# A change to a kernel

A Trainium2 kernel in raw Bass. Each change is traced through the code before it is run; then its result is given, and at the end why.

## The inputs

From the reference program:

~~~python
kernel_name = 'mk_adj_preln_d1_adj_r2_ff9b28'
_drawn_inputs = setup_inputs
def setup_inputs(seed: int=0):
    np.random.seed(seed)
    _w = jnp.asarray
    def _rec_inputs():
        import jax
        import jax.numpy as jnp
        _gk = jax.random.key(seed)
        x = -0.0005963 + 1.001 * jax.random.normal(jax.random.fold_in(_gk, 1), (2048, 256), jnp.float32)
        _w = (1.0 + jnp.arange(2048, dtype=jnp.float32)) ** (-0.5)
        _w = _w / _w.mean()
        _pij = jnp.clip(0.0078125 * _w[:, None] * _w[None, :], 0.0, 1.0)
        _a = jax.random.uniform(jax.random.fold_in(_gk, 2), (2048, 2048)) < _pij
        _af = _a.astype(jnp.float32)
        adj = _af
        return (x, adj)
    x, adj = _rec_inputs()
    def _L0_gnn_setup():
        import jax, jax.numpy as jnp
        import numpy as np
        N = 3072
        D_IN = 256
        D_OUT = 256
        DENSITY = 0.005
        key = jax.random.key(seed)
        ks = jax.random.split(key, 12)
        x = jax.random.normal(ks[0], (N, D_IN), dtype=jnp.float32)
        adj_a = (jax.random.uniform(ks[1], (N, N)) < DENSITY).astype(jnp.float32)
        adj_b = (jax.random.uniform(ks[2], (N, N)) < DENSITY).astype(jnp.float32)
        W_sa = jax.random.normal(ks[3], (D_IN, D_OUT), dtype=jnp.float32) * (1.414 / np.sqrt(D_IN + D_OUT))
        a_sa = jax.random.normal(ks[4], (1, 2 * D_OUT), dtype=jnp.float32) * (1.414 / np.sqrt(1 + 2 * D_OUT))
        stdv = 1.0 / np.sqrt(D_OUT)
        W_gcnb = jax.random.uniform(ks[5], (D_IN, D_OUT), minval=-stdv, maxval=stdv, dtype=jnp.float32)
        b_gcnb = jax.random.uniform(ks[6], (D_OUT,), minval=-stdv, maxval=stdv, dtype=jnp.float32)
        s = 1.0 / np.sqrt(2 * D_IN)
        Wa = jax.random.uniform(ks[7], (1, 2 * D_IN), minval=-s, maxval=s, dtype=jnp.float32)
        ba = jax.random.uniform(ks[8], (1,), minval=-s, maxval=s, dtype=jnp.float32)
        Wb = jax.random.uniform(ks[9], (1, 2 * D_IN), minval=-s, maxval=s, dtype=jnp.float32)
        bb = jax.random.uniform(ks[10], (1,), minval=-s, maxval=s, dtype=jnp.float32)
        return {'x': x, 'adj_a': adj_a, 'adj_b': adj_b, 'W_sa': W_sa, 'a_sa': a_sa, 'W_gcnb': W_gcnb, 'b_gcnb': b_gcnb, 'Wa': Wa, 'ba': ba, 'Wb': Wb, 'bb': bb}
    _L0_gnn_all = _L0_gnn_setup()
    _L0_gnn_in = {k: v for k, v in _L0_gnn_all.items() if k in ('W_sa', 'a_sa', 'W_gcnb', 'b_gcnb', 'Wa', 'ba', 'Wb', 'bb')}
    del _L0_gnn_all
    return {'x': x, 'adj': adj, 'L0_gnn_W_sa': _L0_gnn_in['W_sa'], 'L0_gnn_a_sa': _L0_gnn_in['a_sa'], 'L0_gnn_W_gcnb': _L0_gnn_in['W_gcnb'], 'L0_gnn_b_gcnb': _L0_gnn_in['b_gcnb'], 'L0_gnn_Wa': _L0_gnn_in['Wa'], 'L0_gnn_ba': _L0_gnn_in['ba'], 'L0_gnn_Wb': _L0_gnn_in['Wb'], 'L0_gnn_bb': _L0_gnn_in['bb']}
def setup_inputs(seed=0):
    import zlib
    import numpy as np
    out = dict(_drawn_inputs(seed))
    spreads = {}
    factors = {'L0_gnn_W_sa': 2.942, 'L0_gnn_a_sa': 8.0, 'L0_gnn_b_gcnb': 23.426, 'L0_gnn_Wa': 4.262}
    for name, (base, spread) in spreads.items():
        noise = np.random.default_rng([zlib.crc32(name.encode()), seed]).standard_normal(out[name].shape)
        drawn = base * np.exp(spread * noise) if base else spread * noise
        out[name] = jnp.asarray(drawn.astype(out[name].dtype))
    for name, factor in factors.items():
        out[name] = (out[name] * factor).astype(out[name].dtype)
    return out
~~~

## The kernel

This version passes the check below.

~~~python
from contextlib import ExitStack
import math
import concourse.bass as bass
from concourse import mybir
F32 = mybir.dt.float32
F16 = mybir.dt.float16
I32 = mybir.dt.int32
ALU = mybir.AluOpType
ACT = mybir.ActivationFunctionType
P = 128
N = 2048
D = 256
NT = N // P
KT = D // P
GT = 4
NG = NT // GT
CW = 256
NCH = N // CW
TPC = CW // P
NP = NT // 2
HALF = NP // 2
RING = 4
LAG = 2
BANK = 512
WB = 3
H0_SCALE = 2.0 ** 11
W_SCALE = 2.0 ** 5
PROD = H0_SCALE * W_SCALE
MV_SCALE = 2.0 ** 4
E_SCALE = 2.0 ** 15
FAR = 60000.0
LN_EPS = 1e-5
SUM_EPS = 1e-5
SLOPE = 0.01
MAGIC = float(0x5f3759df)
SL, SR, UA, UB, CA, CB = range(6)
NX = 6
C_AVEC, C_GATE, C_BAB, C_BIAS = 0, 4, 12, 14
C_WT = C_BIAS + D
C_END = C_WT + KT * D
def build(nc, x, adj_t, weights, consts, out):
    with ExitStack() as ctx:
        def sb(name, shape, dt):
            return ctx.enter_context(nc.sbuf_tensor(name, shape, dt))
        def sem(name):
            return ctx.enter_context(nc.semaphore(name))
        ps = ctx.enter_context(nc.psum_tensor("ps", [P, 8, BANK], F32))
        w_sb = sb("w_sb", [P, KT, 2, D], F32)
        c_sb = sb("c_sb", [P, C_END], F32)
        w_hi = sb("w_hi", [P, KT, 2, D], F16)
        w_lo = sb("w_lo", [P, KT, 2, D], F16)
        wx = sb("wx", [P, KT, NX], F32)
        wx_hi = sb("wx_hi", [P, KT, NX], F16)
        wx_lo = sb("wx_lo", [P, KT, NX], F16)
        ident = sb("ident", [P, P], F32)
        log_e = sb("log_e", [P, 1], F32)
        x_sb = sb("x_sb", [P, NT, D], F32)
        stats = sb("stats", [P, NT, 6], F32)
        mean_var = sb("mean_var", [P, NT, 2], F32)
        var_s = sb("var_s", [P, NT], F32)
        half_bits = sb("half_bits", [P, NT], F32)
        guess = sb("guess", [P, NT], F32)
        shift = sb("shift", [P, NT], F32)
        ratio = sb("ratio", [P, NT], F32)
        newton = sb("newton", [P, NT], F32)
        corr = sb("corr", [P, NT], F32)
        xn = sb("xn", [P, 2, GT, D], F32)
        h0t_hi = sb("h0t_hi", [P, KT, N], F16)
        h0t_lo = sb("h0t_lo", [P, KT, N], F16)
        mv_hi = sb("mv_hi", [P, NT, 2, D + 2], F16)
        mv_lo = sb("mv_lo", [P, NT, 2, D + 2], F16)
        exs = sb("exs", [P, NT, NX], F32)
        factor_r = sb("factor_r", [P, NT], F32)
        factor_l = sb("factor_l", [P, NT], F32)
        scale_a = sb("scale_a", [P, NT], F32)
        scale_b = sb("scale_b", [P, NT], F32)
        columns = sb("columns", [P, NT, 3], F32)
        eps_col = sb("eps_col", [P, NT], F32)
        gate_c = sb("gate_c", [P, NT, 2], F32)
        sl_row = sb("sl_row", [P, N], F32)
        adj16 = sb("adj16", [P, 2, NT, CW], F16)
        far = sb("far", [P, 2, 2 * HALF, CW], F16)
        e_raw = sb("e_raw", [P, RING, 2, CW], F32)
        e_hi = sb("e_hi", [P, NT, CW], F16)
        e_lo = sb("e_lo", [P, NT, CW], F16)
        gate_in = sb("gate_in", [P, 2, TPC, 2], F32)
        gate_t = sb("gate_t", [P, 2, TPC, 2], F32)
        gate_b = sb("gate_b", [P, 2, TPC], F32)
        den = sb("den", [P, 2, TPC], F32)
        rden = sb("rden", [P, 2, TPC], F32)
        weight_a = sb("weight_a", [P, 2, TPC], F32)
        part_b = sb("part_b", [P, TPC, D], F32)
        gated_b = sb("gated_b", [P, 2, TPC, D], F32)
        logit = sb("logit", [P, TPC, D], F32)
        res = sb("res", [P, 2, TPC, D], F32)
        w_landed = sem("w_landed")
        c_landed = sem("c_landed")
        x_landed = [sem(f"x_landed{g}") for g in range(NG)]
        adj_landed = [[sem(f"adj_landed{s}{h}") for h in range(2)] for s in range(2)]
        ident_ready = sem("ident_ready")
        consts_ready = sem("consts_ready")
        wl_product = sem("wl_product")
        wx_scaled = sem("wx_scaled")
        wx_high = sem("wx_high")
        wx_ready = sem("wx_ready")
        w_high = sem("w_high")
        w_ready = sem("w_ready")
        stats_done = sem("stats_done")
        moments_done = sem("moments_done")
        var_scaled = sem("var_scaled")
        bits_halved = sem("bits_halved")
        guess_ready = sem("guess_ready")
        shift_ready = sem("shift_ready")
        newton_step = sem("newton_step")
        corr_ready = sem("corr_ready")
        normed = sem("normed")
        last_normed = sem("last_normed")
        xh_ready = sem("xh_ready")
        turned = sem("turned")
        h0t_high = sem("h0t_high")
        h0t_ready = sem("h0t_ready")
        narrow_product = sem("narrow_product")
        exs_ready = sem("exs_ready")
        factors_done = sem("factors_done")
        scales_ready = sem("scales_ready")
        columns_scaled = sem("columns_scaled")
        columns_high = sem("columns_high")
        narrow_ready = sem("narrow_ready")
        sl_turned = sem("sl_turned")
        sl_ready = sem("sl_ready")
        wide_product = sem("wide_product")
        wide_high = sem("wide_high")
        wide_ready = sem("wide_ready")
        far_ready = sem("far_ready")
        z_done = sem("z_done")
        exp_done = sem("exp_done")
        e_high = sem("e_high")
        e_ready = sem("e_ready")
        pair_used = sem("pair_used")
        b_done = sem("b_done")
        last_tile_done = sem("last_tile_done")
        gate_arg = sem("gate_arg")
        b_read = sem("b_read")
        gate_tanh = sem("gate_tanh")
        gate_b_done = sem("gate_b_done")
        b_gated = sem("b_gated")
        den_done = sem("den_done")
        rden_done = sem("rden_done")
        weight_done = sem("weight_done")
        a_read = sem("a_read")
        tanh_done = sem("tanh_done")
        res_ready = sem("res_ready")
        res_free = [sem(f"res_free{s}") for s in range(2)]
        wt_sb = c_sb[:, C_WT:C_END].rearrange("p (k d) -> p k d", k=KT)
        def t_bank(g, k):
            return ps[:, 2 * (g % 2) + k, :]
        def wide_bank(t):
            return ps[:, 4 + t % WB, :].rearrange("p (m d) -> p m d", m=2)
        narrow_bank = ps[:, 7, 0:8 * NT].rearrange("p (t n) -> p t n", n=8)
        wl_bank = ps[:, 7, 8 * NT:8 * NT + 2 * KT].rearrange("p (k n) -> p k n", k=KT)
        def a_bank(s, q):
            return ps[:, 4 * s + q, 0:D + 1]
        def b_bank(s, q):
            return ps[:, 4 * s + TPC + q, 0:D + 2]
        last_halves = (slice(D // 2, D), slice(0, D // 2))
        last_banks = (4 + TPC - 1, TPC - 1)
        block = ctx.enter_context(nc.Block())
        @block.sync
        def _(sp):
            for g in range(NG):
                sp.dma_start(x_sb[:, g * GT:(g + 1) * GT, :], x[:, g * GT:(g + 1) * GT, :]).then_inc(x_landed[g], 16)
            with sp.Fori(0, NCH // 2 - 1) as r:
                for s in range(2):
                    c = r * 2 + s
                    sp.wait_ge(res_ready, c + 1)
                    sp.dma_start(out[:, bass.ds(c * TPC, TPC), :], res[:, s, :, :]).then_inc(res_free[s], 16)
            sp.wait_ge(res_ready, NCH - 1)
            sp.dma_start(out[:, NT - 2 * TPC:NT - TPC, :], res[:, 0, :, :]).then_inc(res_free[0], 16)
            sp.wait_ge(res_ready, NCH)
            sp.dma_start(out[:, NT - 2, :], res[:, 1, 0, :]).then_inc(res_free[1], 16)
            for k, cols in enumerate(last_halves):
                sp.wait_ge(res_ready, NCH + 1 + k)
                sp.dma_start(out[:, NT - 1, cols], res[:, 1, 1, cols]).then_inc(res_free[1], 16)
            sp.wait_ge(res_free[0], 16 + 16 * (NCH // 2))
            sp.wait_ge(res_free[1], 16 + 16 * (NCH // 2 + 2))
        @block.gpsimd
        def _(pool):
            def load_adj(s, c):
                for half in range(2):
                    js = slice(half * NT // 2, (half + 1) * NT // 2)
                    pool.dma_start(adj16[:, s, js, :], adj_t[bass.ds(c, 1), :, js, :])\
                        .then_inc(adj_landed[s][half], 16)
            def correct(g):
                ts = slice(g * GT, (g + 1) * GT)
                u, n, y = ratio[:, ts], newton[:, ts], corr[:, ts]
                step = g * 11
                pool.wait_ge(guess_ready, g + 1)
                pool.tensor_tensor(n, guess[:, ts], guess[:, ts], ALU.mult).then_inc(newton_step, 1)
                pool.wait_ge(newton_step, step + 1)
                pool.tensor_tensor(u, n, var_s[:, ts], ALU.mult).then_inc(newton_step, 1)
                pool.wait_ge(newton_step, step + 2)
                pool.tensor_scalar(y, u, -0.5, 1.5, ALU.mult, ALU.add).then_inc(newton_step, 1)
                for i in range(2):
                    step = g * 11 + 3 + 4 * i
                    pool.wait_ge(newton_step, step)
                    pool.tensor_tensor(n, y, y, ALU.mult).then_inc(newton_step, 1)
                    pool.wait_ge(newton_step, step + 1)
                    pool.tensor_tensor(n, n, u, ALU.mult).then_inc(newton_step, 1)
                    pool.wait_ge(newton_step, step + 2)
                    pool.tensor_scalar(n, n, -0.5, 1.5, ALU.mult, ALU.add).then_inc(newton_step, 1)
                    pool.wait_ge(newton_step, step + 3)
                    pool.tensor_tensor(y, y, n, ALU.mult).then_inc(newton_step, 1)
                pool.wait_ge(newton_step, g * 11 + 11)
                pool.tensor_scalar(scale_b[:, ts], y, MV_SCALE / PROD, None, ALU.mult).then_inc(corr_ready, 1)
            pool.memset(ident[:, :], 0.0).then_inc(ident_ready, 1)
            pool.wait_ge(ident_ready, 1)
            pool.affine_select(out=ident[:, :], in_=ident[:, :], compare_op=ALU.not_equal, fill=1.0,
                               base=0, pattern=[[-1, P]], channel_multiplier=1).then_inc(ident_ready, 1)
            pool.wait_ge(c_landed, 16)
            pool.tensor_scalar(wx[:, :, UA:UA + 4], c_sb[:, C_GATE:C_GATE + 4 * KT].rearrange("p (k n) -> p k n", k=KT),
                               W_SCALE, None, ALU.mult).then_inc(wx_scaled, 1)
            pool.wait_ge(wx_scaled, 2)
            pool.tensor_copy(wx_hi[:, :, :], wx[:, :, :]).then_inc(wx_high, 1)
            pool.wait_ge(wx_high, 1)
            pool.tensor_tensor(wx_lo[:, :, :], wx[:, :, :], wx_hi[:, :, :], ALU.subtract).then_inc(wx_ready, 1)
            correct(0)
            correct(1)
            pool.wait_ge(x_landed[NG - 1], 16)
            load_adj(0, 0)
            correct(2)
            load_adj(1, 1)
            correct(3)
            pool.wait_ge(factors_done, NG)
            pool.tensor_scalar(columns[:, :, 0], factor_r[:, :], MV_SCALE, None, ALU.mult)
            pool.tensor_scalar(columns[:, :, 1:3], exs[:, :, UA:UA + 2], MV_SCALE, None, ALU.mult).then_inc(columns_scaled, 1)
            pool.tensor_scalar(eps_col[:, :], factor_l[:, :], SUM_EPS * E_SCALE * MV_SCALE, None, ALU.mult)
            for m in range(2):
                pool.tensor_scalar(gate_c[:, :, m], exs[:, :, CA + m], c_sb[:, C_BAB + m:C_BAB + m + 1], None, ALU.add)
            pool.wait_ge(columns_scaled, 1)
            pool.tensor_copy(mv_hi[:, :, 0, D], columns[:, :, 0])
            pool.tensor_copy(mv_hi[:, :, 1, D:D + 2], columns[:, :, 1:3]).then_inc(columns_high, 1)
            pool.wait_ge(columns_high, 1)
            pool.tensor_tensor(mv_lo[:, :, 0, D], columns[:, :, 0], mv_hi[:, :, 0, D], ALU.subtract)
            pool.tensor_tensor(mv_lo[:, :, 1, D:D + 2], columns[:, :, 1:3], mv_hi[:, :, 1, D:D + 2], ALU.subtract)\
                .then_inc(narrow_ready, 1)
            for g in range(NG):
                if g < NG - 1:
                    pool.wait_ge(normed, (g + 1) * GT)
                else:
                    pool.wait_ge(last_normed, GT)
                xs = x_sb[:, g * GT:(g + 1) * GT, :]
                pool.tensor_scalar(xs, xs, 0.5, None, ALU.add).then_inc(xh_ready, 1)
            with pool.Fori(0, NCH // 2 - 1) as r:
                for s in range(2):
                    c = r * 2 + s
                    pool.wait_ge(b_done, (c + 1) * TPC)
                    pool.wait_ge(far_ready, (c + 1) * 2)
                    load_adj(s, c + 2)
        def dve_far(dve, c, s, half, landed):
            dve.wait_ge(adj_landed[s][half], landed)
            if not isinstance(c, int) or c >= 1:
                dve.wait_ge(z_done, c * NP - NP + (half + 1) * HALF)
            js = slice(half * 2 * HALF, (half + 1) * 2 * HALF)
            dve.tensor_scalar(far[:, half, :, :], adj16[:, s, js, :], -FAR, FAR, ALU.mult, ALU.add)\
                .then_inc(far_ready, 1)
        def dve_z(dve, c, p):
            if not isinstance(c, int) or c * NP + p >= RING:
                dve.wait_ge(e_ready, c * NP + p - RING + 1)
            for u in range(2):
                j = 2 * p + u
                ins = dve.scalar_tensor_tensor(out=e_raw[:, p % RING, u, :], in0=sl_row[:, bass.ds(c * CW, CW)],
                                               scalar=exs[:, j, SR:SR + 1], in1=far[:, p // HALF, j % (2 * HALF), :],
                                               op0=ALU.add, op1=ALU.max)
            ins.then_inc(z_done, 1)
        def act_exp(act, p, n):
            act.wait_ge(z_done, n + 1)
            act.activation(e_raw[:, p % RING, :, :], e_raw[:, p % RING, :, :], ACT.Exp,
                           bias=log_e[:, 0:1], scale=SLOPE - 1.0).then_inc(exp_done, 1)
        def act_high(act, p, n):
            if not isinstance(n, int) or n >= NP:
                act.wait_ge(pair_used, n - NP + 1)
            act.wait_ge(exp_done, n + 1)
            act.activation(e_hi[:, 2 * p:2 * p + 2, :], e_raw[:, p % RING, :, :], ACT.Copy).then_inc(e_high, 1)
        def dve_low(dve, p, n):
            dve.wait_ge(e_high, n + 1)
            dve.tensor_tensor(e_lo[:, 2 * p:2 * p + 2, :], e_raw[:, p % RING, :, :],
                              e_hi[:, 2 * p:2 * p + 2, :], ALU.subtract).then_inc(e_ready, 1)
        def dve_part_b(dve, c, s):
            dve.wait_ge(b_done, c * TPC + TPC)
            bank = ps[:, 4 * s + TPC:4 * s + 2 * TPC, :]
            dve.scalar_tensor_tensor(out=gate_in[:, s, :, :], in0=bank[:, :, D:D + 2], scalar=1.0 / MV_SCALE,
                                     in1=gate_c[:, bass.ds(c * TPC, TPC), :], op0=ALU.mult, op1=ALU.add).then_inc(gate_arg, 1)
            if not isinstance(c, int) or c >= 1:
                dve.wait_ge(b_gated, c * TPC)
            bias = c_sb[:, C_BIAS:C_BIAS + D].rearrange("p (o d) -> p o d", o=1).broadcast_to([P, TPC, D])
            dve.scalar_tensor_tensor(out=part_b[:, :, :], in0=bank[:, :, 0:D], scalar=1.0 / MV_SCALE,
                                     in1=bias, op0=ALU.mult, op1=ALU.add).then_inc(b_read, 1)
        def act_gates(act, c, s):
            act.wait_ge(gate_arg, c + 1)
            act.activation(gate_t[:, s, :, :], gate_in[:, s, :, :], ACT.Tanh, scale=0.5).then_inc(gate_tanh, 1)
        def dve_gate_b(dve, c, s):
            dve.wait_ge(gate_tanh, c + 1)
            dve.tensor_scalar(gate_b[:, s, :], gate_t[:, s, :, 1], 1.0, None, ALU.add).then_inc(gate_b_done, 1)
        def act_gated_b(act, c, s):
            act.wait_ge(b_read, c + 2)
            act.wait_ge(gate_b_done, c + 1)
            for q in range(TPC):
                act.activation(gated_b[:, s, q, :], part_b[:, q, :], ACT.Copy, scale=gate_b[:, s, q:q + 1]).then_inc(b_gated, 1)
        def dve_den(dve, c, s, q, nq, n):
            if nq == TPC:
                dve.wait_ge(pair_used, (c + 1) * NP)
            else:
                dve.wait_ge(last_tile_done, q + 1)
            dve.tensor_tensor(den[:, s, q:q + nq], ps[:, 4 * s + q:4 * s + q + nq, D], eps_col[:, bass.ds(c * TPC + q, nq)],
                              ALU.add).then_inc(den_done, 1)
        def dve_rden(dve, s, q, nq, n):
            dve.wait_ge(den_done, n + 1)
            dve.reciprocal(rden[:, s, q:q + nq], den[:, s, q:q + nq]).then_inc(rden_done, 1)
        def dve_weight_a(dve, c, s, q, nq, n):
            dve.wait_ge(rden_done, n + 1)
            dve.wait_ge(gate_tanh, c + 1)
            dve.scalar_tensor_tensor(out=weight_a[:, s, q:q + nq], in0=gate_t[:, s, q:q + nq, 0], scalar=1.0,
                                     in1=rden[:, s, q:q + nq], op0=ALU.add, op1=ALU.mult).then_inc(weight_done, 1)
        def dve_logit(dve, c, s, q, nq, n):
            dve.wait_ge(weight_done, n + 1)
            for qq in range(q, q + nq):
                dve.wait_ge(b_gated, c * TPC + qq + 1)
                ins = dve.scalar_tensor_tensor(out=logit[:, qq, :], in0=a_bank(s, qq)[:, 0:D], scalar=weight_a[:, s, qq:qq + 1],
                                               in1=gated_b[:, s, qq, :], op0=ALU.mult, op1=ALU.add)
            ins.then_inc(a_read, 1)
        def dve_logit_half(dve, bank, cols, done):
            dve.wait_ge(weight_done, NCH + 1)
            dve.wait_ge(b_gated, NT)
            dve.wait_ge(last_tile_done, done)
            dve.scalar_tensor_tensor(out=logit[:, TPC - 1, cols], in0=bank[:, cols], scalar=weight_a[:, 1, TPC - 1:TPC],
                                     in1=gated_b[:, 1, TPC - 1, cols], op0=ALU.mult, op1=ALU.add).then_inc(a_read, 1)
        def act_tanh(act, q, nq, n, cols=slice(0, D)):
            act.wait_ge(a_read, n + 2)
            act.activation(logit[:, q:q + nq, cols], logit[:, q:q + nq, cols], ACT.Tanh, scale=0.25).then_inc(tanh_done, 1)
        def dve_result(dve, c, s, q, nq, n, stores, cols=slice(0, D)):
            dve.wait_ge(tanh_done, n + 1)
            dve.wait_ge(res_free[s], 16 * stores + 16)
            dve.scalar_tensor_tensor(out=res[:, s, q:q + nq, cols], in0=logit[:, q:q + nq, cols], scalar=0.5,
                                     in1=x_sb[:, bass.ds(c * TPC + q, nq), cols], op0=ALU.mult, op1=ALU.add).then_inc(res_ready, 1)
        @block.scalar
        def _(act):
            act.dma_start(c_sb[:, :], consts).then_inc(c_landed, 16)
            act.dma_start(w_sb[:, :, :, :], weights).then_inc(w_landed, 16)
            def norm(g):
                act.wait_ge(shift_ready, g + 1)
                if g >= 2:
                    act.wait_ge(turned, g - 1)
                for t in range(g * GT, (g + 1) * GT):
                    act.activation(xn[:, g % 2, t % GT, :], x_sb[:, t, :], ACT.Identity, bias=shift[:, t:t + 1],
                                   scale=guess[:, t:t + 1]).then_inc(normed, 1)
            def relu_high(g):
                act.wait_ge(turned, g + 1)
                for k in range(KT):
                    act.activation(h0t_hi[:, k, g * GT * P:(g + 1) * GT * P], t_bank(g, k), ACT.Relu).then_inc(h0t_high, 1)
            def factors(g):
                ts = slice(g * GT, (g + 1) * GT)
                act.wait_ge(exs_ready, g + 1)
                act.activation(factor_r[:, ts], exs[:, ts, SR], ACT.Exp, scale=-SLOPE)
                act.activation(factor_l[:, ts], exs[:, ts, SL], ACT.Exp, scale=SLOPE).then_inc(factors_done, 1)
            def wide_highs(g, half):
                act.wait_ge(scales_ready, g + 1)
                for t in range(g * GT + 2 * half, g * GT + 2 * half + 2):
                    act.wait_ge(wide_product, t + 1)
                    act.activation(mv_hi[:, t, 0, 0:D], wide_bank(t)[:, 0, :], ACT.Copy, scale=scale_a[:, t:t + 1])
                    act.activation(mv_hi[:, t, 1, 0:D], wide_bank(t)[:, 1, :], ACT.Copy, scale=scale_b[:, t:t + 1])\
                        .then_inc(wide_high, 1)
            def sl_rows(first, last, bank):
                cols = slice(first * CW, (last + 1) * CW)
                act.wait_ge(sl_turned, last + 1)
                act.activation(sl_row[:, cols], bank, ACT.Copy).then_inc(sl_ready, 1)
            def chunk0_w(p):
                act_exp(act, p, p)
                if p:
                    act_high(act, p - 1, p - 1)
            norm(0)
            act.wait_ge(wl_product, 1)
            act.activation(wx[:, :, 0:2], wl_bank, ACT.Copy, scale=W_SCALE).then_inc(wx_scaled, 1)
            act.wait_ge(w_landed, 16)
            for k in range(KT):
                act.activation(w_hi[:, k, :, :], w_sb[:, k, :, :], ACT.Copy, scale=W_SCALE).then_inc(w_high, 1)
            relu_high(0)
            norm(1)
            relu_high(1)
            factors(0)
            norm(2)
            act.wait_ge(consts_ready, 1)
            wide_highs(0, 0)
            factors(1)
            wide_highs(0, 1)
            relu_high(2)
            wide_highs(1, 0)
            factors(2)
            sl_rows(0, 0, ps[:, 0, 0:CW])
            wide_highs(1, 1)
            chunk0_w(0)
            relu_high(3)
            wide_highs(2, 0)
            chunk0_w(1)
            factors(3)
            wide_highs(2, 1)
            chunk0_w(2)
            wide_highs(3, 0)
            chunk0_w(3)
            sl_rows(1, 1, ps[:, 0, CW:2 * CW])
            for b in range(1, NCH // 2):
                sl_rows(2 * b, 2 * b + 1, ps[:, b, :])
            wide_highs(3, 1)
            for p in range(4, NP):
                chunk0_w(p)
            def step(c, s, whole):
                for p in range(NP):
                    n = c * NP + p
                    act_exp(act, p, n)
                    act_high(act, (p - 1) % NP, n - 1)
                    if p == 1:
                        act_gates(act, c - 1, 1 - s)
                    if p == 4:
                        act_gated_b(act, c - 1, 1 - s)
                    if whole and p == 5:
                        act_tanh(act, 0, TPC, c - 2)
            step(1, 1, False)
            with act.Fori(0, NCH // 2 - 1) as r:
                for s in range(2):
                    step(r * 2 + s + 2, s, True)
            act_high(act, NP - 1, NCH * NP - 1)
            act_tanh(act, 0, TPC, NCH - 2)
            act_gates(act, NCH - 1, 1)
            act_gated_b(act, NCH - 1, 1)
            act_tanh(act, 0, 1, NCH - 1)
            for k, cols in enumerate(last_halves):
                act_tanh(act, 1, 1, NCH + k, cols)
        @block.vector
        def _(dve):
            for s in range(2):
                dve.engine_nop().then_inc(res_free[s], 16)
            dve.memset(log_e[:, :], math.log(E_SCALE)).then_inc(consts_ready, 1)
            def moments(g):
                dve.wait_ge(x_landed[g], 16)
                for t in range(g * GT, (g + 1) * GT):
                    dve.bn_stats(stats[:, t, :], x_sb[:, t, :]).then_inc(stats_done, 1)
                for t in range(g * GT, (g + 1) * GT):
                    dve.wait_ge(stats_done, t + 1)
                    dve.bn_aggr(mean_var[:, t, :], stats[:, t, :]).then_inc(moments_done, 1)
            def guesses(g):
                ts = slice(g * GT, (g + 1) * GT)
                dve.wait_ge(moments_done, (g + 1) * GT)
                dve.tensor_scalar(var_s[:, ts], mean_var[:, ts, 1], LN_EPS, H0_SCALE ** -2, ALU.add, ALU.mult).then_inc(var_scaled, 1)
                dve.wait_ge(var_scaled, g + 1)
                dve.tensor_scalar(half_bits[:, ts].bitcast(I32), var_s[:, ts].bitcast(I32), 1, None,
                                  ALU.logical_shift_right).then_inc(bits_halved, 1)
                dve.wait_ge(bits_halved, g + 1)
                dve.tensor_scalar(guess[:, ts].bitcast(I32), half_bits[:, ts].bitcast(I32), -1.0, MAGIC,
                                  ALU.mult, ALU.add).then_inc(guess_ready, 1)
                dve.wait_ge(guess_ready, g + 1)
                dve.scalar_tensor_tensor(out=shift[:, ts], in0=mean_var[:, ts, 0], scalar=-1.0, in1=guess[:, ts],
                                         op0=ALU.mult, op1=ALU.mult).then_inc(shift_ready, 1)
            def norm_last():
                dve.wait_ge(shift_ready, NG)
                dve.wait_ge(turned, NG - 2)
                for t in range(NT - GT, NT):
                    dve.tensor_scalar(xn[:, (NG - 1) % 2, t % GT, :], x_sb[:, t, :], guess[:, t:t + 1], shift[:, t:t + 1],
                                      ALU.mult, ALU.add).then_inc(last_normed, 1)
            def relu_low(g):
                for k in range(KT):
                    cols = slice(g * GT * P, (g + 1) * GT * P)
                    dve.wait_ge(h0t_high, g * KT + k + 1)
                    dve.scalar_tensor_tensor(out=h0t_lo[:, k, cols], in0=t_bank(g, k), scalar=0.0,
                                             in1=h0t_hi[:, k, cols], op0=ALU.max, op1=ALU.subtract).then_inc(h0t_ready, 1)
            def narrow_results(g):
                ts = slice(g * GT, (g + 1) * GT)
                dve.wait_ge(narrow_product, g + 1)
                dve.wait_ge(corr_ready, g + 1)
                cb = corr[:, ts].rearrange("p (t o) -> p t o", o=1).broadcast_to([P, GT, NX])
                dve.scalar_tensor_tensor(out=exs[:, ts, :], in0=narrow_bank[:, ts, 0:NX], scalar=1.0 / PROD, in1=cb,
                                         op0=ALU.mult, op1=ALU.mult).then_inc(exs_ready, 1)
            def row_scales(g):
                ts = slice(g * GT, (g + 1) * GT)
                dve.wait_ge(factors_done, g + 1)
                dve.tensor_tensor(scale_a[:, ts], factor_r[:, ts], scale_b[:, ts], ALU.mult).then_inc(scales_ready, 1)
            def wide_lows(g, half):
                dve.wait_ge(scales_ready, g + 1)
                for t in range(g * GT + 2 * half, g * GT + 2 * half + 2):
                    dve.wait_ge(wide_high, t + 1)
                    dve.scalar_tensor_tensor(out=mv_lo[:, t, 0, 0:D], in0=wide_bank(t)[:, 0, :], scalar=scale_a[:, t:t + 1],
                                             in1=mv_hi[:, t, 0, 0:D], op0=ALU.mult, op1=ALU.subtract)
                    dve.scalar_tensor_tensor(out=mv_lo[:, t, 1, 0:D], in0=wide_bank(t)[:, 1, :], scalar=scale_b[:, t:t + 1],
                                             in1=mv_hi[:, t, 1, 0:D], op0=ALU.mult, op1=ALU.subtract).then_inc(wide_ready, 1)
            def chunk0_w(p):
                if p % HALF == 0:
                    dve_far(dve, 0, 0, p // HALF, 16)
                    dve.wait_ge(far_ready, p // HALF + 1)
                if p == 0:
                    dve.wait_ge(sl_ready, 1)
                dve.wait_ge(exs_ready, 2 * p // GT + 1)
                dve_z(dve, 0, p)
                if p >= LAG:
                    dve_low(dve, p - LAG, p - LAG)
            moments(0)
            guesses(0)
            moments(1)
            guesses(1)
            for k in range(KT):
                dve.wait_ge(w_high, k + 1)
                dve.scalar_tensor_tensor(out=w_lo[:, k, :, :], in0=w_sb[:, k, :, :], scalar=W_SCALE,
                                         in1=w_hi[:, k, :, :], op0=ALU.mult, op1=ALU.subtract).then_inc(w_ready, 1)
            relu_low(0)
            moments(2)
            narrow_results(0)
            guesses(2)
            row_scales(0)
            relu_low(1)
            moments(3)
            guesses(3)
            wide_lows(0, 0)
            narrow_results(1)
            wide_lows(0, 1)
            row_scales(1)
            relu_low(2)
            norm_last()
            wide_lows(1, 0)
            narrow_results(2)
            chunk0_w(0)
            wide_lows(1, 1)
            row_scales(2)
            relu_low(3)
            chunk0_w(1)
            wide_lows(2, 0)
            narrow_results(3)
            chunk0_w(2)
            wide_lows(2, 1)
            row_scales(3)
            chunk0_w(3)
            wide_lows(3, 0)
            chunk0_w(4)
            wide_lows(3, 1)
            for p in range(5, NP):
                chunk0_w(p)
            def step(c, s, landed, whole, stores):
                for p in range(NP):
                    if p % HALF == 0:
                        dve_far(dve, c, s, p // HALF, landed)
                        dve.wait_ge(far_ready, c * 2 + p // HALF + 1)
                    dve_z(dve, c, p)
                    dve_low(dve, (p - LAG) % NP, c * NP + p - LAG)
                    if p == 0:
                        dve_part_b(dve, c - 1, 1 - s)
                    if p == 2:
                        dve_gate_b(dve, c - 1, 1 - s)
                    if whole and p == 0:
                        dve_den(dve, c - 2, s, 0, TPC, c - 2)
                    if whole and p == 1:
                        dve_rden(dve, s, 0, TPC, c - 2)
                    if whole and p == 2:
                        dve_weight_a(dve, c - 2, s, 0, TPC, c - 2)
                    if whole and p == 3:
                        dve_logit(dve, c - 2, s, 0, TPC, c - 2)
                    if whole and p == 6:
                        dve_result(dve, c - 2, s, 0, TPC, c - 2, stores)
            dve.wait_ge(wide_ready, NT)
            dve.engine_nop().then_inc(a_read, 1)
            dve.engine_nop().then_inc(b_read, 1)
            dve.wait_ge(sl_ready, 1 + NCH // 2)
            dve.wait_ge(narrow_ready, 1)
            step(1, 1, 16, False, 0)
            dve.wait_ge(xh_ready, NG)
            with dve.Fori(0, NCH // 2 - 1) as r:
                for s in range(2):
                    step(r * 2 + s + 2, s, r * 16 + 32, True, r)
            for p in range(NP - LAG, NP):
                dve_low(dve, p, NCH * NP - NP + p)
            last = NCH - 1
            dve_den(dve, last - 1, 0, 0, TPC, last - 1)
            dve_rden(dve, 0, 0, TPC, last - 1)
            dve_weight_a(dve, last - 1, 0, 0, TPC, last - 1)
            dve_logit(dve, last - 1, 0, 0, TPC, last - 1)
            dve_part_b(dve, last, 1)
            dve_result(dve, last - 1, 0, 0, TPC, last - 1, NCH // 2 - 1)
            dve_gate_b(dve, last, 1)
            dve_den(dve, last, 1, 0, 1, last)
            dve_rden(dve, 1, 0, 1, last)
            dve_weight_a(dve, last, 1, 0, 1, last)
            dve_logit(dve, last, 1, 0, 1, last)
            dve_result(dve, last, 1, 0, 1, last, NCH // 2 - 1)
            dve_den(dve, last, 1, 1, 1, last + 1)
            dve_rden(dve, 1, 1, 1, last + 1)
            dve_weight_a(dve, last, 1, 1, 1, last + 1)
            for k, cols in enumerate(last_halves):
                dve_logit_half(dve, ps[:, last_banks[k], :], cols, 2 + k)
                dve_result(dve, last, 1, 1, 1, last + 1 + k, NCH // 2 - 1, cols)
        @block.tensor
        def _(pe):
            pe.wait_ge(c_landed, 16)
            for k in range(KT):
                for m in range(KT):
                    ins = pe.matmul(wl_bank[:, k, :], wt_sb[:, m, k * P:(k + 1) * P],
                                    c_sb[:, C_AVEC + 2 * m:C_AVEC + 2 * m + 2], start=(m == 0), stop=(m == KT - 1))
            ins.then_inc(wl_product, 1)
            three = [(k, a, b) for k in range(KT) for a, b in ((0, 0), (0, 1), (1, 0))]
            h0t = (h0t_hi, h0t_lo)
            def turn(g):
                if g >= 2:
                    pe.wait_ge(h0t_ready, (g - 1) * KT)
                for t in range(GT):
                    if g < NG - 1:
                        pe.wait_ge(normed, g * GT + t + 1)
                    else:
                        pe.wait_ge(last_normed, t + 1)
                    for k in range(KT):
                        ins = pe.transpose(t_bank(g, k)[:, t * P:(t + 1) * P], xn[:, g % 2, t, k * P:(k + 1) * P], ident[:, :])
                ins.then_inc(turned, 1)
            def narrow(g):
                pe.wait_ge(h0t_ready, (g + 1) * KT)
                if g:
                    pe.wait_ge(exs_ready, g)
                for t in range(g * GT, (g + 1) * GT):
                    for i, (k, a, b) in enumerate(three):
                        ins = pe.matmul(narrow_bank[:, t, 0:NX], h0t[a][:, k, t * P:(t + 1) * P],
                                        (wx_hi, wx_lo)[b][:, k, :], start=(i == 0), stop=(i == len(three) - 1))
                ins.then_inc(narrow_product, 1)
            def sl_rows(c):
                bank = ps[:, c // 2, (c % 2) * CW:(c % 2 + 1) * CW]
                pe.wait_ge(exs_ready, c * TPC // GT + 1)
                pe.wait_ge(h0t_ready, (NG if c else 3) * KT)
                if c == 1:
                    pe.wait_ge(sl_ready, 1)
                for q in range(TPC):
                    ins = pe.transpose(bank[:, q * P:(q + 1) * P], exs[:, c * TPC + q, SL:SL + 1].broadcast_to([P, P]),
                                       ident[:, :])
                ins.then_inc(sl_turned, 1)
            def wide(g, half):
                for t in range(g * GT + 2 * half, g * GT + 2 * half + 2):
                    if t >= WB:
                        pe.wait_ge(wide_ready, t - WB + 1)
                    for i, (k, a, b) in enumerate(three):
                        ins = pe.matmul(wide_bank(t), h0t[a][:, k, t * P:(t + 1) * P],
                                        (w_hi, w_lo)[b][:, k, :, :], start=(i == 0), stop=(i == len(three) - 1))
                    ins.then_inc(wide_product, 1)
            pe.wait_ge(ident_ready, 2)
            turn(0)
            turn(1)
            pe.wait_ge(wx_ready, 1)
            narrow(0)
            pe.wait_ge(w_ready, KT)
            wide(0, 0)
            narrow(1)
            wide(0, 1)
            turn(2)
            wide(1, 0)
            narrow(2)
            sl_rows(0)
            wide(1, 1)
            turn(3)
            wide(2, 0)
            narrow(3)
            wide(2, 1)
            wide(3, 0)
            for c in range(1, NCH):
                sl_rows(c)
            wide(3, 1)
            pe.wait_ge(sl_ready, 1 + NCH // 2)
            pe.wait_ge(narrow_ready, 1)
            def adj_products(c, s, q):
                for j in range(NT):
                    if isinstance(c, int) and c == 0 and q == 0:
                        pe.wait_ge(wide_ready, j + 1)
                    cols = slice(q * P, (q + 1) * P)
                    pe.matmul(b_bank(s, q), adj16[:, s, j, cols], mv_hi[:, j, 1, :], start=(j == 0), stop=False)
                    ins = pe.matmul(b_bank(s, q), adj16[:, s, j, cols], mv_lo[:, j, 1, :], start=False, stop=(j == NT - 1))
                ins.then_inc(b_done, 1)
            def w_products(s, q, j):
                cols = slice(q * P, (q + 1) * P)
                pe.matmul(a_bank(s, q), e_hi[:, j, cols], mv_lo[:, j, 0, 0:D + 1], start=(j == 0), stop=False)
                pe.matmul(a_bank(s, q), e_hi[:, j, cols], mv_hi[:, j, 0, 0:D + 1], start=False, stop=False)
                return pe.matmul(a_bank(s, q), e_lo[:, j, cols], mv_hi[:, j, 0, 0:D + 1], start=False, stop=(j == NT - 1))
            def chunk(c, s, landed):
                if not isinstance(c, int) or c >= 1:
                    pe.wait_ge(b_read, c)
                for half in range(2):
                    pe.wait_ge(adj_landed[s][half], landed)
                for q in range(TPC):
                    adj_products(c, s, q)
                if not isinstance(c, int) or c >= 1:
                    pe.wait_ge(a_read, c)
                if isinstance(c, int) and c == NCH - 1:
                    for j in range(NT):
                        if j % 2 == 0:
                            pe.wait_ge(e_ready, c * NP + j // 2 + 1)
                        ins = w_products(s, 0, j)
                    ins.then_inc(last_tile_done, 1)
                    for k, cols in enumerate(last_halves):
                        if k == 1:
                            pe.wait_ge(a_read, NCH)
                            width = D // 2
                        else:
                            width = D // 2 + 1
                        cols = slice(cols.start, cols.start + width)
                        bank = ps[:, last_banks[k], cols]
                        for j in range(NT):
                            i1 = slice(P, 2 * P)
                            pe.matmul(bank, e_hi[:, j, i1], mv_lo[:, j, 0, cols], start=(j == 0), stop=False)
                            pe.matmul(bank, e_hi[:, j, i1], mv_hi[:, j, 0, cols], start=False, stop=False)
                            ins = pe.matmul(bank, e_lo[:, j, i1], mv_hi[:, j, 0, cols], start=False, stop=(j == NT - 1))
                        ins.then_inc(last_tile_done, 1)
                    return
                for j in range(NT):
                    if j % 2 == 0:
                        pe.wait_ge(e_ready, c * NP + j // 2 + 1)
                    for q in range(TPC):
                        ins = w_products(s, q, j)
                    if j % 2 == 1:
                        ins.then_inc(pair_used, 1)
            chunk(0, 0, 16)
            with pe.Fori(0, NCH // 2 - 1) as r:
                chunk(r * 2 + 1, 1, r * 16 + 16)
                chunk(r * 2 + 2, 0, r * 16 + 32)
            chunk(NCH - 1, 1, 16 * NCH // 2)
def kernel(x, adj, L0_gnn_W_sa, L0_gnn_a_sa, L0_gnn_W_gcnb, L0_gnn_b_gcnb, L0_gnn_Wa, L0_gnn_ba, L0_gnn_Wb, L0_gnn_bb):
    import numpy as np
    import concourse.bacc as bacc
    from concourse.bass_utils import run_bass_kernel_spmd
    x, adj, w_sa, a_sa, w_g, b_g, w_a, b_a, w_b, b_b = (np.asarray(a) for a in (
        x, adj, L0_gnn_W_sa, L0_gnn_a_sa, L0_gnn_W_gcnb, L0_gnn_b_gcnb, L0_gnn_Wa, L0_gnn_ba, L0_gnn_Wb, L0_gnn_bb))
    weights = np.stack([w_sa, w_g]).reshape(2, KT, P, D).transpose(2, 1, 0, 3)
    wt = w_sa.T.reshape(KT, P, D).transpose(1, 0, 2).reshape(P, KT * D)
    a_vec = a_sa.reshape(2, KT, P).transpose(2, 1, 0).reshape(P, 2 * KT)
    halves = np.stack([w_a.reshape(2, D)[0], w_b.reshape(2, D)[0], w_a.reshape(2, D)[1], w_b.reshape(2, D)[1]])
    gates = halves.reshape(4, KT, P).transpose(2, 1, 0).reshape(P, 4 * KT)
    rows = [np.broadcast_to(v.reshape(1, -1), (P, v.size)) for v in (b_a, b_b, b_g)]
    consts = np.concatenate([a_vec, gates, *rows, wt], axis=1)
    x_l = x.reshape(NT, P, D).transpose(1, 0, 2)
    adj_t = adj.reshape(NCH, CW, NT, P).transpose(0, 3, 2, 1)
    arrays = {"x": x_l, "adj_t": adj_t, "weights": weights, "consts": consts}
    arrays = {f"in_{k}": np.ascontiguousarray(v) for k, v in arrays.items()}
    nc = bacc.Bacc("TRN2", target_bir_lowering=False, num_devices=1)
    args = [nc.dram_tensor(k, v.shape, mybir.dt.from_np(v.dtype), kind="ExternalInput").ap() for k, v in arrays.items()]
    out = nc.dram_tensor("out", (P, NT, D), F32, kind="ExternalOutput").ap()
    build(nc, *args, out)
    got = run_bass_kernel_spmd(nc, [arrays], core_ids=[0])
    return np.asarray(got.results[0]["out"]).transpose(1, 0, 2).reshape(N, D)
~~~

## The check

Each version is built for the chip and then run in the instruction-level simulator with its race detector on. The run must end, and the outputs must be finite and agree with the reference within bounds. A version can fail by a data race, a semaphore race, a deadlock, NaN or inf, wrong values, a read of memory that it has not written, or a refusal by the build. The simulator fills memory that was never written with NaN and refuses most reads of bytes that still belong to an earlier tile.

## Change 1, to the kernel above

~~~diff
--- before.py
+++ after.py
@@ -28,7 +28,6 @@
 PROD = H0_SCALE * W_SCALE
 MV_SCALE = 2.0 ** 4
 E_SCALE = 2.0 ** 15
-FAR = 60000.0
 LN_EPS = 1e-5
 SUM_EPS = 1e-5
 SLOPE = 0.01
@@ -53,7 +52,6 @@
         wx_hi = sb("wx_hi", [P, KT, NX], F16)
         wx_lo = sb("wx_lo", [P, KT, NX], F16)
         ident = sb("ident", [P, P], F32)
-        log_e = sb("log_e", [P, 1], F32)
         x_sb = sb("x_sb", [P, NT, D], F32)
         stats = sb("stats", [P, NT, 6], F32)
         mean_var = sb("mean_var", [P, NT, 2], F32)
@@ -76,10 +74,10 @@
         scale_b = sb("scale_b", [P, NT], F32)
         columns = sb("columns", [P, NT, 3], F32)
         eps_col = sb("eps_col", [P, NT], F32)
+        exp_bias = sb("exp_bias", [P, NT], F32)
         gate_c = sb("gate_c", [P, NT, 2], F32)
         sl_row = sb("sl_row", [P, N], F32)
         adj16 = sb("adj16", [P, 2, NT, CW], F16)
-        far = sb("far", [P, 2, 2 * HALF, CW], F16)
         e_raw = sb("e_raw", [P, RING, 2, CW], F32)
         e_hi = sb("e_hi", [P, NT, CW], F16)
         e_lo = sb("e_lo", [P, NT, CW], F16)
@@ -98,7 +96,6 @@
         x_landed = [sem(f"x_landed{g}") for g in range(NG)]
         adj_landed = [[sem(f"adj_landed{s}{h}") for h in range(2)] for s in range(2)]
         ident_ready = sem("ident_ready")
-        consts_ready = sem("consts_ready")
         wl_product = sem("wl_product")
         wx_scaled = sem("wx_scaled")
         wx_high = sem("wx_high")
@@ -131,9 +128,9 @@
         wide_product = sem("wide_product")
         wide_high = sem("wide_high")
         wide_ready = sem("wide_ready")
-        far_ready = sem("far_ready")
-        z_done = sem("z_done")
+        bias_ready = sem("bias_ready")
         exp_done = sem("exp_done")
+        masked = sem("masked")
         e_high = sem("e_high")
         e_ready = sem("e_ready")
         pair_used = sem("pair_used")
@@ -254,32 +251,26 @@
                 for s in range(2):
                     c = r * 2 + s
                     pool.wait_ge(b_done, (c + 1) * TPC)
-                    pool.wait_ge(far_ready, (c + 1) * 2)
+                    pool.wait_ge(masked, (c + 1) * NP)
                     load_adj(s, c + 2)
-        def dve_far(dve, c, s, half, landed):
-            dve.wait_ge(adj_landed[s][half], landed)
-            if not isinstance(c, int) or c >= 1:
-                dve.wait_ge(z_done, c * NP - NP + (half + 1) * HALF)
-            js = slice(half * 2 * HALF, (half + 1) * 2 * HALF)
-            dve.tensor_scalar(far[:, half, :, :], adj16[:, s, js, :], -FAR, FAR, ALU.mult, ALU.add)\
-                .then_inc(far_ready, 1)
-        def dve_z(dve, c, p):
+        def act_exp(act, c, p):
             if not isinstance(c, int) or c * NP + p >= RING:
-                dve.wait_ge(e_ready, c * NP + p - RING + 1)
+                act.wait_ge(e_ready, c * NP + p - RING + 1)
             for u in range(2):
                 j = 2 * p + u
-                ins = dve.scalar_tensor_tensor(out=e_raw[:, p % RING, u, :], in0=sl_row[:, bass.ds(c * CW, CW)],
-                                               scalar=exs[:, j, SR:SR + 1], in1=far[:, p // HALF, j % (2 * HALF), :],
-                                               op0=ALU.add, op1=ALU.max)
-            ins.then_inc(z_done, 1)
-        def act_exp(act, p, n):
-            act.wait_ge(z_done, n + 1)
-            act.activation(e_raw[:, p % RING, :, :], e_raw[:, p % RING, :, :], ACT.Exp,
-                           bias=log_e[:, 0:1], scale=SLOPE - 1.0).then_inc(exp_done, 1)
+                ins = act.activation(e_raw[:, p % RING, u, :], sl_row[:, bass.ds(c * CW, CW)], ACT.Exp,
+                                     bias=exp_bias[:, j:j + 1], scale=SLOPE - 1.0)
+            ins.then_inc(exp_done, 1)
+        def dve_mask(dve, c, s, p, landed):
+            dve.wait_ge(exp_done, c * NP + p + 1)
+            if p % HALF == 0:
+                dve.wait_ge(adj_landed[s][p // HALF], landed)
+            dve.scalar_tensor_tensor(out=e_raw[:, p % RING, :, :], in0=e_raw[:, p % RING, :, :], scalar=E_SCALE,
+                                     in1=adj16[:, s, 2 * p:2 * p + 2, :], op0=ALU.min, op1=ALU.mult).then_inc(masked, 1)
         def act_high(act, p, n):
             if not isinstance(n, int) or n >= NP:
                 act.wait_ge(pair_used, n - NP + 1)
-            act.wait_ge(exp_done, n + 1)
+            act.wait_ge(masked, n + 1)
             act.activation(e_hi[:, 2 * p:2 * p + 2, :], e_raw[:, p % RING, :, :], ACT.Copy).then_inc(e_high, 1)
         def dve_low(dve, p, n):
             dve.wait_ge(e_high, n + 1)
@@ -374,7 +365,8 @@
                 act.wait_ge(sl_turned, last + 1)
                 act.activation(sl_row[:, cols], bank, ACT.Copy).then_inc(sl_ready, 1)
             def chunk0_w(p):
-                act_exp(act, p, p)
+                act.wait_ge(bias_ready, 2 * p // GT + 1)
+                act_exp(act, 0, p)
                 if p:
                     act_high(act, p - 1, p - 1)
             norm(0)
@@ -388,7 +380,6 @@
             relu_high(1)
             factors(0)
             norm(2)
-            act.wait_ge(consts_ready, 1)
             wide_highs(0, 0)
             factors(1)
             wide_highs(0, 1)
@@ -415,7 +406,7 @@
             def step(c, s, whole):
                 for p in range(NP):
                     n = c * NP + p
-                    act_exp(act, p, n)
+                    act_exp(act, c, p)
                     act_high(act, (p - 1) % NP, n - 1)
                     if p == 1:
                         act_gates(act, c - 1, 1 - s)
@@ -438,7 +429,6 @@
         def _(dve):
             for s in range(2):
                 dve.engine_nop().then_inc(res_free[s], 16)
-            dve.memset(log_e[:, :], math.log(E_SCALE)).then_inc(consts_ready, 1)
             def moments(g):
                 dve.wait_ge(x_landed[g], 16)
                 for t in range(g * GT, (g + 1) * GT):
@@ -480,6 +470,9 @@
                                          op0=ALU.mult, op1=ALU.mult).then_inc(exs_ready, 1)
             def row_scales(g):
                 ts = slice(g * GT, (g + 1) * GT)
+                dve.wait_ge(exs_ready, g + 1)
+                dve.tensor_scalar(exp_bias[:, ts], exs[:, ts, SR], SLOPE - 1.0, math.log(E_SCALE),
+                                  ALU.mult, ALU.add).then_inc(bias_ready, 1)
                 dve.wait_ge(factors_done, g + 1)
                 dve.tensor_tensor(scale_a[:, ts], factor_r[:, ts], scale_b[:, ts], ALU.mult).then_inc(scales_ready, 1)
             def wide_lows(g, half):
@@ -491,13 +484,7 @@
                     dve.scalar_tensor_tensor(out=mv_lo[:, t, 1, 0:D], in0=wide_bank(t)[:, 1, :], scalar=scale_b[:, t:t + 1],
                                              in1=mv_hi[:, t, 1, 0:D], op0=ALU.mult, op1=ALU.subtract).then_inc(wide_ready, 1)
             def chunk0_w(p):
-                if p % HALF == 0:
-                    dve_far(dve, 0, 0, p // HALF, 16)
-                    dve.wait_ge(far_ready, p // HALF + 1)
-                if p == 0:
-                    dve.wait_ge(sl_ready, 1)
-                dve.wait_ge(exs_ready, 2 * p // GT + 1)
-                dve_z(dve, 0, p)
+                dve_mask(dve, 0, 0, p, 16)
                 if p >= LAG:
                     dve_low(dve, p - LAG, p - LAG)
             moments(0)
@@ -542,10 +529,7 @@
                 chunk0_w(p)
             def step(c, s, landed, whole, stores):
                 for p in range(NP):
-                    if p % HALF == 0:
-                        dve_far(dve, c, s, p // HALF, landed)
-                        dve.wait_ge(far_ready, c * 2 + p // HALF + 1)
-                    dve_z(dve, c, p)
+                    dve_mask(dve, c, s, p, landed)
                     dve_low(dve, (p - LAG) % NP, c * NP + p - LAG)
                     if p == 0:
                         dve_part_b(dve, c - 1, 1 - s)
~~~

### Trace

1. The diff, in order.
   - `FAR`, `log_e`, `far`, `consts_ready`, `far_ready` and `z_done` go. `exp_bias [P, NT]` F32 and the semaphores `bias_ready` and `masked` come.
   - Pool's reload of `adj16` waits on `masked` instead of `far_ready`.
   - `dve_far` and `dve_z` go. `act_exp` now reads `sl_row` and `exp_bias` and writes `e_raw`. The new `dve_mask` does min and mult in place on `e_raw` with `adj16`.
   - `act_high` waits on `masked` instead of `exp_done`.
   - ACT's `chunk0_w` waits on `bias_ready`. ACT's `consts_ready` wait goes.
   - `row_scales` writes `exp_bias`.
   - DVE's `chunk0_w` loses its waits on `far_ready`, `sl_ready` and `exs_ready`. Both `step` functions take the new calls.

2. Arithmetic. Before, z = max(sl+sr, far) with far 0 or 60000, then exp(-0.99 z + ln E). Now exp(-0.99 sl + (-0.99 sr + ln E)), min with E, times adj. For adj = 1, min(E·exp(-0.99 z), E) equals E·exp(-0.99 max(z, 0)). For adj = 0 both give 0. The algebra agrees.

3. Can the exponential overflow, now that the clamp follows it? The argument passes 88.7 when sl+sr is below about -79. The factors 2.942 and 8.0 give sl and sr a spread of roughly 14 each, plus a common offset, so the lowest of 4M pairs could come near -90. An inf in `e_raw` becomes 32768 under `ALU.min` before anything else uses it, and 32768·0 is 0. No NaN forms and the outputs stay finite. A small doubt remains over an inf in an intermediate value.

4. `exp_bias`. `row_scales(g)` waits `exs_ready` g+1, writes 4 columns and increments `bias_ready`. ACT's `chunk0_w(p)` waits 2p//4+1: p=0 gives 1, p=2 gives 2, p=6 gives 4. The later chunks follow a wait of 4. This is ordered. The operand is a `[P, 1]` F32 bias, which the Trainium skill allows.

5. The `e_raw` ring. Pair n uses slot n%4. `act_exp` for n=4 waits `e_ready` 1, that is, `dve_low` of n=0, which itself waited for `e_high` 1. Both readers of the old slot are therefore done. `dve_mask` waits `exp_done` n+1, `act_high` waits `masked` n+1 and `dve_low` waits `e_high` n+1. For n=63 the waits are 60, 64, 64 and 64. The in-place chain is ordered.

6. `adj16`. `dve_mask` waits on half 0 at p=0 and half 1 at p=4. Pool reloads slot s after `masked` reaches (c+1)·8 and `b_done` reaches (c+1)·2, so both readers are finished. For c=0 that is 8 and 2; for c=5, 48 and 12. This closes.

7. Deadlock in chunk 0?
   - DVE's `chunk0_w(0)` needs `exp_done` 1. ACT reaches it after `wide_highs(1, 1)`, which needs `wide_product` 8. PE's tile 7 needs `wide_ready` 5, from `wide_lows(1, 0)`, which DVE issues before `chunk0_w(0)`.
   - DVE's `chunk0_w(1)` needs ACT past `wide_highs(2, 0)`: `wide_product` 10 needs `wide_ready` 7, from `wide_lows(1, 1)`, already issued.
   - `chunk0_w(3)` needs `wide_highs(3, 0)`, hence `scales_ready` 4, from `row_scales(3)` just before it.
   - `chunk0_w(4)` needs `wide_product` 16, hence `wide_ready` 13, from `wide_lows(3, 0)`, also before it.
   - In the loop, exp of n needs low of n-4, and DVE does low of n-2 after mask of n.
   No cycle appears.

8. `sl_row`, whose reader has moved from DVE to ACT. The write is `act.activation(sl_row[:, cols], bank, ACT.Copy).then_inc(sl_ready, 1)`. The old reader on DVE had `if p == 0: dve.wait_ge(sl_ready, 1)` in chunk 0, and `dve.wait_ge(sl_ready, 1 + NCH // 2)` before `step(1, ...)`. The first wait is removed. The second stays on DVE, which no longer reads `sl_row`. ACT's new path is `sl_rows(0, 0, ...)`, `wide_highs(1, 1)`, `chunk0_w(0)`, and the exponential reads `sl_row[:, 0:256]`. Does any ACT wait in between imply `sl_ready` 1?

9. The waits in between are `scales_ready` 2, `wide_product` 7 and 8, and `bias_ready` 1. `scales_ready` 2 comes from `row_scales(1)`, and `bias_ready` 1 from `row_scales(0)`; both depend only on early factors. `wide_product` 8 depends on `wide_ready` 5, whose `wide_high` for tile 4 was issued by ACT ahead of `sl_rows`. PE waits on `sl_ready` only in `sl_rows(1)`, after `wide(3, 0)`, so that wait does not stand before products 7 and 8. For n=0 `act_exp` takes no `e_ready` wait. No semaphore path runs from the Copy to the exponential.

10. Does the shared queue order them? The Trainium skill calls ACT's queue strict FIFO, but its Vector page warns that a same-engine read after a write is not made safe by issue order: a following instruction was measured reading stale data, a ScalarE accumulator output used as the next `scale` operand included. Its note that one intervening DVE op removed the staleness is a measurement on hardware, not a declared ordering. The code follows the same discipline: ACT's former `act_high` waited on ACT's own `exp_done`, and `wide_lows` waits on DVE's own `scales_ready`. The four activations of `wide_highs(1, 1)` stand between, which makes a stale value unlikely, but they are not a wait on the write.

11. Later chunks. `step(1, 1, False)` reads `sl_row[:, 256:512]`, written by `sl_rows(1, 1, ...)`. Its first exponential waits `e_ready` 5, reached through DVE's chunk 0, ahead of DVE's own wait on `sl_ready` 5. Here a path may exist indirectly: `masked` and `e_ready` for later pairs follow later ACT exponentials, and those were issued after the Copy. That again leans on in-order completion on ACT. For chunk 0, pairs 0 to 3, even this roundabout path is missing at p=0.

12. Weighing. Arithmetic, ring, reload and progress all close. The `sl_row` read by ACT, with the waits left on DVE or removed, has nothing declared between writer and reader, on every schedule. The doubts are whether the detector treats two ACT instructions on one queue as ordered, and the possible inf. The forecast is a data race on `sl_row`, first at `act_exp(act, 0, 0)`.

Verdict before the run: it fails with a data race (chance of passing: 33 in 100).

### Result

The version failed with a data race.

~~~text
RaceCondition: Single-core race (core 0)
READ(sl_row) without proper synchronization with prior op WRITE(sl_row) which is Activation instruction #42, but this READ is only synchronized with Activation instructions through #39.
Prior Instruction I-341 : ACT Activation wait:S[sl_turned]>=1 out=[dt.float32@sl_row_set:[[2048, 128], [1, 256]]] in=[dt.float32@ps_set:[[4096, 128], [1, 256]], 0, 1, 0] func=ActivationFunctionType.Copy  update:S[sl_ready]++1
Current Instruction I-350 : ACT Activation wait:S[bias_ready]>=1 out=[dt.float32@e_raw_set:[[2048, 128], [1, 256]]] in=[dt.float32@sl_row_set:[[2048, 128], [1, 256]], dt.float32@exp_bias_set:[[16, 128], [1, 1]], -0.99, 0] func=ActivationFunctionType.Exp 
~~~

## Trying a fix

Steps 8 to 10 found this fault. I-341, Activation #42, is the Copy of `sl_rows(0, 0, ...)`; I-350 is the first exponential, waiting on `bias_ready` and synchronized only through #39. ACT must wait on `sl_ready`; step 11's chunk 1 read needs all five increments.

~~~diff
--- before.py
+++ after.py
@@ -366,4 +366,6 @@
                 act.activation(sl_row[:, cols], bank, ACT.Copy).then_inc(sl_ready, 1)
             def chunk0_w(p):
+                if p == 0:
+                    act.wait_ge(sl_ready, 1)
                 act.wait_ge(bias_ready, 2 * p // GT + 1)
                 act_exp(act, 0, p)
@@ -415,4 +417,5 @@
                     if whole and p == 5:
                         act_tanh(act, 0, TPC, c - 2)
+            act.wait_ge(sl_ready, 1 + NCH // 2)
             step(1, 1, False)
             with act.Fori(0, NCH // 2 - 1) as r:
~~~

The first wait counts the Copy of chunk 0 and the second counts 1 + 1 + 3 = 5 Copies, so every exponential follows the write of its `sl_row` columns. All counted increments are issued on ACT before the waits, and later ones follow the first wait, so neither a deadlock nor a semaphore race should arise. The main remaining risk is an infinite exponential before `ALU.min`, which the race may have hidden; the clamp should remove it. Chance of passing: 86 in 100.

The patched version produced NaN or inf.

~~~text
NonfiniteError: dt.float32@sl_row_set:[[2048, 128], [1, 256]]_acted has 1 nonfinite elements, 0.0030517578125%
~~~

### A second try, on top of the first

The race on `sl_row` is gone; it had hidden the overflow doubted in step 3. The message names an activation over 128 × 256 = 32768 elements of `sl_row`, one of them nonfinite: 0.00305%. Its input name fits the Exp in `act_exp`. With bias -0.99 sr + ln E, the argument passes 88.7 once sl+sr is below about -79, and `ALU.min` in `dve_mask` comes too late for the check. The change set this off by moving the clamp behind the exponential. A repair has to keep the Exp result finite. Clamping sl and sr apart could alter a positive sum, so a common factor of 2^-64 goes into `exp_bias` and the clamp, and `act_high` and `dve_low` multiply it back by exact powers of two.

~~~diff
--- before.py
+++ after.py
@@ -29,4 +29,5 @@
 MV_SCALE = 2.0 ** 4
 E_SCALE = 2.0 ** 15
+E_DOWN = 2.0 ** -64
 LN_EPS = 1e-5
 SUM_EPS = 1e-5
@@ -266,5 +267,5 @@
             if p % HALF == 0:
                 dve.wait_ge(adj_landed[s][p // HALF], landed)
-            dve.scalar_tensor_tensor(out=e_raw[:, p % RING, :, :], in0=e_raw[:, p % RING, :, :], scalar=E_SCALE,
+            dve.scalar_tensor_tensor(out=e_raw[:, p % RING, :, :], in0=e_raw[:, p % RING, :, :], scalar=E_SCALE * E_DOWN,
                                      in1=adj16[:, s, 2 * p:2 * p + 2, :], op0=ALU.min, op1=ALU.mult).then_inc(masked, 1)
         def act_high(act, p, n):
@@ -272,9 +273,9 @@
                 act.wait_ge(pair_used, n - NP + 1)
             act.wait_ge(masked, n + 1)
-            act.activation(e_hi[:, 2 * p:2 * p + 2, :], e_raw[:, p % RING, :, :], ACT.Copy).then_inc(e_high, 1)
+            act.activation(e_hi[:, 2 * p:2 * p + 2, :], e_raw[:, p % RING, :, :], ACT.Copy, scale=1.0 / E_DOWN).then_inc(e_high, 1)
         def dve_low(dve, p, n):
             dve.wait_ge(e_high, n + 1)
-            dve.tensor_tensor(e_lo[:, 2 * p:2 * p + 2, :], e_raw[:, p % RING, :, :],
-                              e_hi[:, 2 * p:2 * p + 2, :], ALU.subtract).then_inc(e_ready, 1)
+            dve.scalar_tensor_tensor(out=e_lo[:, 2 * p:2 * p + 2, :], in0=e_raw[:, p % RING, :, :], scalar=1.0 / E_DOWN,
+                                     in1=e_hi[:, 2 * p:2 * p + 2, :], op0=ALU.mult, op1=ALU.subtract).then_inc(e_ready, 1)
         def dve_part_b(dve, c, s):
             dve.wait_ge(b_done, c * TPC + TPC)
@@ -475,5 +476,5 @@
                 ts = slice(g * GT, (g + 1) * GT)
                 dve.wait_ge(exs_ready, g + 1)
-                dve.tensor_scalar(exp_bias[:, ts], exs[:, ts, SR], SLOPE - 1.0, math.log(E_SCALE),
+                dve.tensor_scalar(exp_bias[:, ts], exs[:, ts, SR], SLOPE - 1.0, math.log(E_SCALE * E_DOWN),
                                   ALU.mult, ALU.add).then_inc(bias_ready, 1)
                 dve.wait_ge(factors_done, g + 1)
~~~

The factor lowers each argument by 44.4, so overflow needs sl+sr below about -124, against an estimated low near -90 to -100. Values that fp16 can still hold, down to 2^-24, become 2^-88 and stay normal in fp32. The order of waits is unchanged. The risks are a wider spread than estimated and rounding of a few 1e-6 in the larger bias and argument, which the bounds should probably admit. Chance of passing: 87 in 100.

The patched version passed the check.

The run confirms that the waits and the lowered argument together pass; nothing ran on a chip. The waits cure the race, the scaling keeps the exponential finite on these inputs, and the exponential stays on ACT. By the algebra `ALU.min` would have turned the inf into the same 32768, so the scaling answers the check's rule and is not shown to correct an output. Try 1's "needs all five increments" is false: chunk 1 reads columns covered by the second increment; the wait for 5 covers later chunks too, and was not tested alone. The larger bias rounds more coarsely. Sums below about -124 would still overflow.

## Why change 1 failed

The rule that decides the race is in the message: off PE, issue order on one engine does not count as completion of an earlier write. Before the change the reader was on DVE, and `dve.wait_ge(sl_ready, 1)` supplied the order.

The second rule is the check's: a nonfinite result of an activation stops the run even where a later clamp would remove it in the algebra. Before the change, `ALU.max` against a `far` of 0 or 60000 came first. With its slope of -0.99 the exponential then had an argument of at most ln E, about 10.4. A clamp bounds only what comes after it, so once it follows the exponential, the scale of the exponential itself must leave room for the lowest sum.

Harm from the race on a chip is unclear. The Trainium skill's VectorE page reports stale same-engine reads between consecutive instructions, and one intervening DVE op removed them; here four activations intervene on ACT, a case not run.

The trace in hindsight. The forecast was right about the race, and steps 8 to 10 decided it.

Step 9, "PE waits on `sl_ready` only in `sl_rows(1)`", is false: PE also has `pe.wait_ge(sl_ready, 1 + NCH // 2)`, a wait for 5 after `wide(3, 1)`. It too comes later than products 7 and 8, so the conclusion stands. Step 9, "both depend only on early factors", is also false: `bias_ready` 1 follows `dve.wait_ge(exs_ready, g + 1)` and comes before the `factors_done` wait.

The first result settles step 12's doubt about two ACT instructions on one queue. The second settles the doubt in step 3: an inf does occur, and the check stops at it before `ALU.min` acts. The arithmetic therefore did not close as step 12 weighed it. The patched version keeps the clamp after the exponential and lowers the argument instead.

To carry over. When a change moves the reader of a buffer onto the engine that writes it and deletes the old reader's wait, look for a semaphore path from the completion of that write to the first new read; waits reached only through instructions issued before the write do not supply it. When a change also moves a clamp behind an exponential, bound the exponential's argument without the clamp.
